# A change to a kernel

A Trainium2 kernel in raw Bass. Each change is traced through the code before it is run; then its result is given, and at the end why.

## The inputs

From the reference program:

~~~python
kernel_name = 'mk_vit_tower_cls_d4_tok_img768_r4_821ad7'
~~~

The reference program's inputs, by name, type and shape:

~~~text
x: float32 [32, 3, 112, 112]
cls_tok: float32 [1, 1, 192]
L0_tok_ln_weight: float32 [3840]
L0_tok_ln_bias: float32 [3840]
L0_tok_proj_weight: float32 [192, 3840]
L0_tok_proj_bias: float32 [192]
L0_attn_A_log: float32 [192, 16]
L0_attn_D_param: float32 [192]
L0_attn_W_bc: float32 [192, 32]
L0_attn_W_dt: float32 [192, 48]
L0_attn_W_dtp: float32 [48, 192]
L0_attn_b_dt: float32 [192]
L0_attn_rms_scale: float32 [192]
L0_ffn_enc_w: float32 [192, 64]
L0_ffn_enc_b: float32 [64]
L0_ffn_sw_w: float32 [64, 8]
L0_ffn_sw_b: float32 [8]
L0_ffn_w1: float32 [8, 192, 64]
L0_ffn_b1: float32 [8, 64]
L0_ffn_w2: float32 [8, 64, 192]
L0_ffn_b2: float32 [8, 192]
L1_attn_Wq: float32 [192, 192]
L1_attn_bq: float32 [192]
L1_attn_Wk: float32 [192, 192]
L1_attn_bk: float32 [192]
L1_attn_Wv: float32 [192, 192]
L1_attn_bv: float32 [192]
L1_ffn_ln1_g: float32 [192]
L1_ffn_ln1_b: float32 [192]
L1_ffn_qkv_w: float32 [576, 192]
L1_ffn_proj_w: float32 [192, 192]
L1_ffn_proj_b: float32 [192]
L1_ffn_ln2_g: float32 [192]
L1_ffn_ln2_b: float32 [192]
L1_ffn_gate_w: float32 [8, 192]
L1_ffn_gate_b: float32 [8]
L1_ffn_w1: float32 [8, 768, 192]
L1_ffn_b1: float32 [8, 768]
L1_ffn_w2: float32 [8, 192, 768]
L1_ffn_b2: float32 [8, 192]
L2_attn_Wq: float32 [192, 192]
L2_attn_bq: float32 [192]
L2_attn_Wkv: float32 [192, 384]
L2_attn_bkv: float32 [384]
L2_attn_Wproj: float32 [192, 192]
L2_attn_bproj: float32 [192]
L2_attn_scale: float32 [1, 12, 1, 1]
L2_ffn_w_router: float32 [192, 8]
L2_ffn_wi: float32 [8, 192, 768]
L2_ffn_wo: float32 [8, 768, 192]
L3_attn_g_mamba: float32 [192]
L3_attn_w_in: float32 [192, 768]
L3_attn_conv_w: float32 [384, 4]
L3_attn_conv_b: float32 [384]
L3_attn_w_xproj: float32 [384, 33]
L3_attn_w_dt: float32 [1, 384]
L3_attn_b_dt: float32 [384]
L3_attn_A_log: float32 [384, 16]
L3_attn_D_skip: float32 [384]
L3_attn_w_out: float32 [384, 192]
L3_attn_g_moe: float32 [192]
L3_attn_w_router: float32 [192, 8]
L3_attn_g_exp: float32 [8, 192]
L3_attn_w1: float32 [8, 192, 768]
L3_attn_w3: float32 [8, 192, 768]
L3_attn_w2: float32 [8, 768, 192]
L3_ffn_router_w: float32 [16, 192]
L3_ffn_w1: float32 [16, 768, 192]
L3_ffn_v1: float32 [16, 768, 192]
L3_ffn_w2: float32 [16, 192, 768]
~~~

## The kernel

This version passes the check below. Parts that the changes do not touch are left out, as marked.

~~~python
import math
from contextlib import ExitStack, contextmanager
import numpy as np
import concourse.bass as bass
from concourse import mybir
F32 = mybir.dt.float32
BF16 = mybir.dt.bfloat16
ALU = mybir.AluOpType
ACT = mybir.ActivationFunctionType
AX = mybir.AxisListType
IMAGES, SEQ, DIM = 32, 50, 192
TOKENS = IMAGES * SEQ
# ... lines 13 to 15 left out
CHUNK = 4 * TILE
# ... lines 17 to 27 left out
        self.engine, self.sem, self.done, self.offset = engine, sem, 0, None
# ... lines 29 to 38 left out
class Tower:
# ... lines 40 to 45 left out
        self.bank = [stack.enter_context(nc.psum_tensor(f"bank{i}", [128, 512], F32)) for i in range(8)]
# ... lines 47 to 55 left out
    def sbuf(self, name, shape, stack=None, dtype=F32):
        self.tensors += 1
        return (stack or self.stack).enter_context(self.nc.sbuf_tensor(f"{name}_{self.tensors}", shape, dtype))
    def sem(self, name, lasting=False):
        self.sems += 1
        stack = self.stack if lasting else self.new
        sem = stack.enter_context(self.nc.semaphore(f"{name}_{self.sems}"))
        if not lasting:
            self.mine.append(sem)
        return sem
# ... lines 66 to 217 left out
def normalise(t, src, eps, *, keep=None, centred=True, gain=None, bias=None, feature_major=True):
    nc = t.nc
    DEPTH = 4
    with ExitStack() as st:
# ... lines 222 to 229 left out
        with t.block() as block:
# ... lines 231 to 272 left out
            def _(act):
                act.wait_ge(var_done, 1)
                nc.scalar.activation(sd[:, 1, :], sd[:, 0, :], ACT.Sqrt).then_inc(root_done, 1)
                if feature_major:
                    act.sem_inc(copied, DEPTH)
                    with act.Fori(0, TILES // DEPTH) as i:
                        for u in range(DEPTH):
                            act.wait_ge(turned, DEPTH * (i + 1) + u + 1)
                            at = bass.ds(TILE * (DEPTH * i + u), TILE)
                            from_psum = t.bank[u][0:HALF, 0:2 * TILE].rearrange("p (k n) -> p k n", k=2)
                            if gain is None:
                                act.sem_inc(t.passed, 1)
                                nc.scalar.activation(t.xT[0:HALF, :, at], from_psum, ACT.Identity).then_inc(copied, 1)
                            else:
                                for k in range(2):
                                    act.sem_inc(t.passed, 1)
                                    last = nc.scalar.activation(
                                        t.xT[0:HALF, k:k + 1, at], from_psum[:, k:k + 1, :], ACT.Identity,
                                        scale=gain[0:HALF, k:k + 1], bias=bias[0:HALF, k:k + 1] if bias is not None else 0.0)
                                last.then_inc(copied, 1)
            @block.tensor
            def _(pe):
                if feature_major:
                    pe.sem_inc(turned, DEPTH)
                    with pe.Fori(0, TILES // DEPTH) as i:
                        for u in range(DEPTH):
                            pe.wait_ge(scaled, DEPTH * i + u + 1)
                            pe.wait_ge(copied, DEPTH * i + u + 1)
                            for k in range(2):
                                last = nc.tensor.transpose(t.bank[u][0:HALF, TILE * k:TILE * (k + 1)],
                                                           xs[:, u, HALF * k:HALF * (k + 1)], ident[0:TILE, 0:TILE])
                            last.then_inc(turned, 1)
def softplus(t, z):
    nc = t.nc
    SPAN = 2 * TILE
    SPANS = TOKENS // SPAN
    parts, groups = z.shape[0], z.shape[1]
    with ExitStack() as st:
        e, w, l, d = (t.sbuf(n, [parts, 2, groups, SPAN], st) for n in ("sp_e", "sp_w", "sp_ln", "sp_d"))
        abs_done, exp_done, w_done, ln_done = t.sem("abs_done"), t.sem("exp_done"), t.sem("w_done"), t.sem("ln_done")
        inv_done, step, merged, out_done = t.sem("inv_done"), t.sem("step"), t.sem("merged"), t.sem("out_done")
        with t.block() as block:
            @block.scalar
            def _(act):
                def exponential(c):
                    act.wait_ge(out_done, c + 1)
                    at = slice(SPAN * c, SPAN * (c + 1))
                    nc.scalar.activation(d[:, c % 2], z[:, :, at], ACT.Abs).then_inc(abs_done, 1)
                    act.wait_ge(abs_done, c + 1)
                    nc.scalar.activation(e[:, c % 2], d[:, c % 2], ACT.Exp, scale=-1.0).then_inc(exp_done, 1)
                nc.scalar.preload_act_table_set("natural_log_exp_and_others")
                exponential(0)
                for c in range(SPANS):
                    if c + 1 < SPANS:
                        exponential(c + 1)
                    act.wait_ge(w_done, c + 1)
                    nc.scalar.activation(l[:, c % 2], w[:, c % 2], ACT.Ln).then_inc(ln_done, 1)
                    act.wait_ge(ln_done, c + 1)
                    act.wait_ge(step, 2 * c + 1)
                    nc.scalar.activation(w[:, c % 2], l[:, c % 2], ACT.Exp, scale=-1.0).then_inc(inv_done, 1)
            @block.vector
            def _(dve):
                def widen(c):
                    dve.wait_ge(exp_done, c + 1)
                    v = c % 2
                    nc.vector.tensor_scalar(w[:, v], e[:, v], 1.0, None, ALU.add).then_inc(w_done, 1)
                    dve.wait_ge(w_done, c + 1)
                    nc.vector.scalar_tensor_tensor(d[:, v], w[:, v], -1.0, e[:, v], ALU.add, ALU.subtract).then_inc(step, 1)
                dve.sem_inc(out_done, 2)
                widen(0)
                for c in range(SPANS):
                    v = c % 2
                    zc = z[:, :, SPAN * c:SPAN * (c + 1)]
                    dve.wait_ge(inv_done, c + 1)
                    nc.vector.tensor_tensor(d[:, v], d[:, v], w[:, v], ALU.mult).then_inc(step, 1)
                    if c + 1 < SPANS:
                        widen(c + 1)
                    dve.wait_ge(step, 2 * c + 2)
                    nc.vector.tensor_tensor(l[:, v], l[:, v], d[:, v], ALU.subtract).then_inc(merged, 1)
                    dve.wait_ge(merged, c + 1)
                    nc.vector.scalar_tensor_tensor(zc, zc, 0.0, l[:, v], ALU.max, ALU.add).then_inc(out_done, 1)
STATES = 16
def scan(t, u, rate, coef, bc, direct, gain, y, bilinear):
    nc = t.nc
    parts, groups = u.shape[0], u.shape[1]
# ... lines 358 to 363 stand in the diff
        with ExitStack() as inner:
            rest = t.sbuf("rest", [2 * STATES, TOKENS], inner)
            part = t.sbuf("part", [2 * STATES, TOKENS], inner, BF16)
            step = t.sem("step")
            with t.block() as block:
                @block.vector
                def _(dve):
                    one = Steps(dve, step)
                    nc.vector.tensor_copy(select[:], t.w["select"][:])
                    one(nc.vector.tensor_copy(thirds[0:2 * STATES, :], bc[0:2 * STATES, :]))
                    one(nc.vector.tensor_tensor(rest[:], bc[0:2 * STATES, :], thirds[0:2 * STATES, :], ALU.subtract))
                    one(nc.vector.tensor_copy(part[:], rest[:]))
                    nc.vector.tensor_copy(thirds[2 * STATES:4 * STATES, :], part[:])
                    one(nc.vector.tensor_tensor(rest[:], rest[:], part[:], ALU.subtract))
                    nc.vector.tensor_copy(thirds[4 * STATES:6 * STATES, :], rest[:])
        den_done, r_done, a_done, w1_done = t.sem("den_done"), t.sem("r_done"), t.sem("a_done"), t.sem("w1_done")
        w2_done, s_done, g_done, summed = t.sem("w2_done"), t.sem("s_done"), t.sem("g_done"), t.sem("summed")
        b_spread, spread, y_done, a_zero = t.sem("b_spread"), t.sem("spread"), t.sem("y_done"), t.sem("a_zero")
        w2, s, g_ = (t.sbuf(n, [parts, SLOTS, CHUNK], st) for n in ("w2", "s", "g"))
        if bilinear:
# ... lines 384 to 390 stand in the diff
            bankA, bankB, bankC, acc = (t.bank[1], t.bank[7]), t.bank[0:1], t.bank[2:4], t.bank[4:7]
        decays = [b[0:parts, 0:CHUNK] for b in bankA]
        ident = t.w["ident"]
        with t.block() as block:
            @block.tensor
            def _(pe):
                pe.sem_inc(summed, SLOTS)
                with pe.Fori(0, CHUNKS) as c:
                    at = bass.ds(CHUNK * c, CHUNK)
                    def sum_states(j):
# ... lines 401 to 407 stand in the diff
                        return nc.tensor.matmul(bank[0:parts, 0:CHUNK], select[:, row:row + 1].to_broadcast([6 * STATES, parts]),
                                                thirds[:, at], start=True, stop=True)
                    def spread_b(n):
                        if bilinear:
                            pe.wait_ge(w2_done, c * jobs + (n - 1) * groups + SLOTS)
                        else:
                            pe.wait_ge(b_copied, c * STATES + n + 2)
                        pe.sem_inc(t.passed, 1)
                        spread_row(bankB[n % len(bankB)], n).then_inc(b_spread, 1)
                    spread_b(0)
# ... lines 418 to 424 stand in the diff
                            for g in range(groups):
                                sum_states((n - 1) * groups + g)
                    for g in range(groups):
                        sum_states((STATES - 1) * groups + g)
            @block.scalar
            def _(act):
                act.wait_ge(a_zero, 1)
                for sem in (den_done, r_done, a_done):
# ... lines 433 to 438 stand in the diff
                    def logarithm(j):
                        n, g = divmod(j, groups)
                        act.wait_ge(r_done, c * jobs + j + 1)
                        act.sem_inc(t.passed, 1)
                        nc.scalar.activation(den[:, j % SLOTS, :], rate[:, g, at], ACT.Ln,
                                             scale=coef[:, g, n:n + 1], bias=1.0).then_inc(den_done, 1)
                    def invert(j):
                        act.wait_ge(den_done, c * jobs + j + 1 + SLOTS)
                        act.wait_ge(a_done, c * jobs + j + 1)
                        act.wait_ge(w1_done, c * jobs + j + 1)
                        nc.scalar.activation(r[:, j % SLOTS, :], den[:, j % SLOTS, :], ACT.Exp, scale=-1.0).then_inc(r_done, 1)
                    def decay(j):
                        n, g = divmod(j, groups)
                        act.wait_ge(s_done, c * jobs + j + 1 + SLOTS - DECAYS)
                        rest = decays[j % DECAYS].rearrange("p (b t) -> p b t", t=SEQ)[:, :, 1:SEQ]
                        if bilinear:
                            act.wait_ge(r_done, c * jobs + j + 1 + SLOTS)
                            nc.scalar.activation(rest, r[:, j % SLOTS, :].rearrange("p (b t) -> p b t", t=SEQ)[:, :, 1:SEQ],
                                                 ACT.Identity, scale=2.0, bias=t.w["minus_one"][0:parts, :]).then_inc(a_done, 1)
                        else:
                            act.sem_inc(t.passed, 1)
                            nc.scalar.activation(rest, rate[:, g, at].rearrange("p (b t) -> p b t", t=SEQ)[:, :, 1:SEQ],
                                                 ACT.Exp, scale=coef[:, g, n:n + 1]).then_inc(a_done, 1)
                    if bilinear:
                        for j in range(jobs + 2):
                            if j < jobs:
                                logarithm(j)
                            if 0 < j <= jobs:
                                invert(j - 1)
                            if j >= 2:
                                decay(j - 2)
                    else:
                        def copy_b(n):
# ... lines 472 to 479 stand in the diff
            @block.gpsimd
            def _(pool):
                if bilinear:
                    pool.sem_inc(w1_done, SLOTS)
                    with pool.Fori(0, CHUNKS) as c:
                        at = bass.ds(CHUNK * c, CHUNK)
                        for j in range(jobs):
                            pool.wait_ge(r_done, c * jobs + j + 1 + SLOTS)
                            pool.wait_ge(w2_done, c * jobs + j + 1)
                            pool.sem_inc(t.passed, 1)
                            nc.gpsimd.tensor_tensor(w1[:, j % SLOTS, :], u[:, j % groups, at], r[:, j % SLOTS, :],
# ... lines 491 to 498 stand in the diff
                            pool.wait_ge(b_copied, c * STATES + n + 3)
# ... lines 500 to 505 stand in the diff
                nc.vector.memset(decays[1], 0.0).then_inc(a_zero, 1)
                for sem in (w2_done, s_done, g_done):
                    dve.sem_inc(sem, SLOTS)
                dve.sem_inc(y_done, 1)
                with dve.Fori(0, CHUNKS) as c:
                    at = bass.ds(CHUNK * c, CHUNK)
                    def weigh(j):
                        dve.wait_ge(w1_done, c * jobs + j + 1 + SLOTS)
                        dve.wait_ge(b_spread, c * STATES + j // groups + 1)
                        nc.vector.tensor_tensor(w2[:, j % SLOTS, :], w1[:, j % SLOTS, :], bankB[j // groups % 2][0:parts, 0:CHUNK],
                                                ALU.mult).then_inc(w2_done, 1)
                    def recur(j):
                        if bilinear:
                            dve.wait_ge(w2_done, c * jobs + j + 1 + SLOTS)
# ... lines 520 to 525 stand in the diff
                        dve.wait_ge(s_done, c * jobs + j + 1 + SLOTS)
                        dve.wait_ge(spread, c * STATES + j // groups + 1)
                        nc.vector.tensor_tensor(g_[:, j % SLOTS, :], s[:, j % SLOTS, :],
                                                bankC[(j // groups) % 2][0:parts, 0:CHUNK], ALU.mult).then_inc(g_done, 1)
                    for j in range(jobs):
                        dve.wait_ge(summed, c * jobs + j + 1)
                        if bilinear:
# ... lines 533 to 543 stand in the diff
                                                              acc[g][0:parts, 0:CHUNK], ALU.mult, ALU.add)
                    last.then_inc(y_done, 1)
def add_back(t, y, dst, weights=None):
    nc = t.nc
    parts, groups = y.shape[0], y.shape[1]
    with ExitStack() as st:
        ys = t.sbuf("ys", [parts, 2, groups, TILE], st)
        staged, turned, added = t.sem("staged"), t.sem("turned"), t.sem("added")
        with t.block() as block:
            @block.scalar
            def _(act):
                with act.Fori(0, TILES // 2) as i:
                    for v in range(2):
                        act.wait_ge(turned, 2 * i + v + 1)
                        act.sem_inc(t.passed, 1)
                        nc.scalar.activation(ys[:, v], y[:, :, bass.ds(TILE * (2 * i + v), TILE)],
                                             ACT.Identity).then_inc(staged, 1)
            @block.tensor
            def _(pe):
                pe.sem_inc(turned, 2)
                with pe.Fori(0, TILES // 2) as i:
                    for v in range(2):
                        pe.wait_ge(staged, 2 * i + v + 1)
                        pe.wait_ge(added, 2 * i + v + 1)
                        for g in range(groups):
                            if weights is None:
                                last = nc.tensor.transpose(t.bank[v][0:TILE, parts * g:parts * (g + 1)], ys[:, v, g, :],
                                                           t.w["ident"][0:parts, 0:parts])
                            else:
                                last = nc.tensor.matmul(t.bank[v][0:TILE, 0:DIM], ys[:, v, g, :], weights(g, i),
                                                        start=(g == 0), stop=(g == groups - 1))
                        last.then_inc(turned, 1)
            @block.vector
            def _(dve):
                dve.sem_inc(added, 2)
                with dve.Fori(0, TILES // 2) as i:
                    for v in range(2):
                        dve.wait_ge(turned, 2 * i + v + 3)
                        tile = dst[:, bass.ds(2 * i + v, 1), :]
                        nc.vector.tensor_tensor(tile, tile, t.bank[v][0:TILE, 0:DIM].unsqueeze(1), ALU.add).then_inc(added, 1)
CLAMP_LO, CLAMP_HI = 0.0001, 10.0
CENTRE, REACH = (CLAMP_HI + CLAMP_LO) / 2.0, (CLAMP_HI - CLAMP_LO) / 2.0
RANK = 48
def layer0_mixer(t):
    nc, w = t.nc, t.w
    normalise(t, t.h, 1e-5)
    with ExitStack() as st:
        bc = t.sbuf("bc", [2 * STATES, TOKENS], st)
        rate = t.sbuf("rate", [HALF, 2, TOKENS], st)
        u = t.sbuf("u", [HALF, 2, TOKENS], st)
        coef = t.sbuf("coef", [HALF, 2, STATES], st)
        low = t.sbuf("low", [RANK, TOKENS], st)
        mult, low_done, up, biased, coef_done = t.sem("mult"), t.sem("low_done"), t.sem("up"), t.sem("biased"), t.sem("coef_done")
        with t.block() as block:
            @block.tensor
            def _(pe):
                pe.sem_inc(low_done, 1)
                pe.sem_inc(biased, 1)
                with pe.Fori(0, CHUNKS) as c:
                    at = bass.ds(CHUNK * c, CHUNK)
                    pe.wait_ge(low_done, 2 * c + 1)
                    for k in range(2):
                        nc.tensor.matmul(t.bank[0][0:2 * STATES, 0:CHUNK], w["L0_W_bc"][:, k, :], t.xT[0:HALF, k, at],
                                         start=(k == 0), stop=(k == 1))
                    for k in range(2):
                        last = nc.tensor.matmul(t.bank[1][0:RANK, 0:CHUNK], w["L0_W_dt"][:, k, :], t.xT[0:HALF, k, at],
                                                start=(k == 0), stop=(k == 1))
                    last.then_inc(mult, 1)
                    pe.wait_ge(low_done, 2 * c + 3)
                    pe.wait_ge(biased, 2 * c + 1)
                    for k in range(2):
                        last = nc.tensor.matmul(t.bank[2 + k][0:HALF, 0:CHUNK], w["L0_W_dtp"][:, HALF * k:HALF * (k + 1)],
                                                low[:, at], start=True, stop=True)
                    last.then_inc(up, 1)
            @block.scalar
            def _(act):
                act.sem_inc(t.passed, 1)
                nc.scalar.activation(coef[:], w["L0_A_log"][:], ACT.Exp).then_inc(coef_done, 1)
                with act.Fori(0, CHUNKS) as c:
                    at = bass.ds(CHUNK * c, CHUNK)
                    act.wait_ge(mult, c + 1)
                    act.sem_inc(t.passed, 1)
                    nc.scalar.activation(bc[:, at], t.bank[0][0:2 * STATES, 0:CHUNK], ACT.Identity).then_inc(low_done, 1)
                    act.sem_inc(t.passed, 1)
                    nc.scalar.activation(low[:, at], t.bank[1][0:RANK, 0:CHUNK], ACT.Identity).then_inc(low_done, 1)
# ... lines 629 to 639 left out
        with ExitStack() as inner:
# ... lines 641 to 643 left out
            scaled, tanh_done, clamped, rooted, summed = t.sem("scaled"), t.sem("tanh_done"), t.sem("clamped"), t.sem("rooted"), t.sem("summed")
            with t.block() as block:
# ... lines 646 to 669 left out
                def _(dve):
                    for k in range(2):
                        xk = t.xT[0:HALF, k, 0:TOKENS].rearrange("p (b t) -> p b t", t=SEQ)
                        uk = u[:, k, :].rearrange("p (b t) -> p b t", t=SEQ)
                        nc.vector.tensor_tensor(uk[:, :, 1:SEQ], xk[:, :, 1:SEQ], xk[:, :, 0:SEQ - 1], ALU.add).then_inc(summed, 1)
                        nc.vector.tensor_copy(uk[:, :, 0:1], xk[:, :, 0:1]).then_inc(summed, 1)
# ... lines 676 to 689 left out
                    dve.wait_ge(summed, 4)
                    nc.vector.scalar_tensor_tensor(flat(u[:]), flat(u[:]), 0.5, flat(sq[:]), ALU.mult, ALU.mult)
        y = rate
        scan(t, u, rate, coef, bc, t.xT, w["L0_D"], y, bilinear=True)
        add_back(t, y, t.h)
def route(t, lhs, gate, experts, picks, masks=None, weights=None, total=None, probs=None):
    nc = t.nc
    size = [TILE, TILES, experts]
    with ExitStack() as st:
# ... lines 699 to 702 left out
        spread = lambda v: v[:].unsqueeze(2).to_broadcast(size)
        first = t.w["first"][0:TILE, 0:experts].unsqueeze(1).to_broadcast(size)
        with t.block() as block:
# ... lines 706 to 717 left out
            def _(dve):
# ... lines 719 to 722 left out
                nc.vector.tensor_tensor(own[:], logits[:], spread(top), ALU.subtract).then_inc(shifted, 1)
                for j in range(picks):
# ... lines 725 to 728 left out
                    one(nc.vector.tensor_tensor(eq[:], logits[:], spread(top), ALU.is_equal))
                    one(nc.vector.tensor_tensor(eq[:], eq[:], first, ALU.mult))
                    one(nc.vector.tensor_reduce(best[:], eq[:], AX.X, ALU.max))
                    one(nc.vector.tensor_tensor(mask[:], eq[:], spread(best), ALU.is_equal))
# ... lines 733 to 740 left out
                if probs is not None:
                    one(nc.vector.tensor_tensor(probs[:], ex[:], spread(total), ALU.mult))
                if weights is not None:
# ... lines 744 to 746 left out
                    one(nc.vector.tensor_tensor(weights[:], ex[:], spread(top), ALU.mult))
def turn(t, src, dst):
# ... lines 749 to 751 left out
    with t.block() as block:
# ... lines 753 to 758 left out
        def _(act):
            for c in range(CHUNKS):
                act.wait_ge(turned, 4 * c + 4)
                nc.scalar.activation(dst[:, CHUNK * c:CHUNK * (c + 1)], t.bank[c][0:n, 0:CHUNK], ACT.Identity)
L0_CODE, L0_EXPERTS = 64, 8
L0_GROUPS = L0_CODE * L0_EXPERTS // 128
def layer0_ffn(t):
    nc, w = t.nc, t.w
    normalise(t, t.h, 1e-5)
    with ExitStack() as st:
# ... lines 769 to 775 left out
        with t.block() as block:
# ... lines 777 to 787 left out
            def _(act):
                for c in range(CHUNKS):
                    act.wait_ge(encoded, c + 1)
                    nc.scalar.activation(code[0:L0_CODE, CHUNK * c:CHUNK * (c + 1)], t.bank[c][0:L0_CODE, 0:CHUNK],
                                         ACT.Identity).then_inc(code_done, 1)
# ... lines 793 to 800 left out
        up_done, act_done, spread, pick_done, down, added = (
            t.sem(n) for n in ("up_done", "act_done", "spread", "pick_done", "down", "added"))
        G = L0_GROUPS
        with t.block() as block:
            @block.tensor
            def _(pe):
                pe.sem_inc(down, 4)
                with pe.Fori(0, CHUNKS) as c:
# ... lines 809 to 815 left out
                    for m in range(G):
                        pe.wait_ge(pick_done, c * G + m + 3)
                        pe.sem_inc(t.passed, 1)
                        nc.tensor.matmul(t.bank[4 + m % 2][:, 0:CHUNK], w["L0_pair"][:, m, :], gate[:, 0, at],
                                         start=True, stop=True).then_inc(spread, 1)
# ... lines 821 to 838 left out
            def _(dve):
                dve.sem_inc(pick_done, G)
                dve.sem_inc(added, 2)
                with dve.Fori(0, CHUNKS) as c:
                    dve.wait_ge(down, 4 * c + 4)
                    for m in range(G):
                        dve.wait_ge(act_done, c * G + m + 1 + G)
                        dve.wait_ge(spread, c * G + m + 1)
# ... lines 847 to 853 left out
def layer1_mixer(t):
    nc, w = t.nc, t.w
    normalise(t, t.h, 1e-5)
    with ExitStack() as st:
# ... lines 858 to 869 left out
        with t.block() as block:
# ... lines 871 to 908 left out
            def _(act):
                nc.scalar.preload_act_table(ACT.Exp)
                with act.Fori(0, TILES // 2) as i:
                    n = lambda u: 2 * i + u + 1
                    for u in range(2):
                        act.wait_ge(projected, n(u) + 2)
                        nc.scalar.activation(qk[:, u], bankP[u][0:HALF, 0:4 * TILE].rearrange("p (m n) -> p m n", m=4),
                                             ACT.Identity).then_inc(qk_done, 1)
# ... lines 917 to 920 left out
                    for u in range(2):
                        act.wait_ge(turned, n(u))
                        nc.scalar.activation(pT[:, u, :], bankP[u][0:TILE, 0:TILE], ACT.Identity).then_inc(pT_done, 1)
# ... lines 924 to 947 left out
def heads_attention(t, wqkv, wproj, dst, unit):
    nc, w = t.nc, t.w
    GROUPS = HEADS // 4
    with ExitStack() as st:
# ... lines 952 to 962 left out
        names = ("zeroed", "ones_done", "staged", "projected", "squared", "summed", "logged", "rooted", "q_done", "v_done", "turned", "qkT_done",
                 "scored", "masked", "max_done", "shifted", "exp_done", "probs_turned", "pT_done", "weighed",
                 "a_done", "a_turned", "aT_done", "out_done", "added", "step", "front_step")
        (zeroed, ones_done, staged, projected, squared, summed, logged, rooted, q_done, v_done, turned, qkT_done, scored, masked, max_done,
# ... lines 967 to 971 left out
        with t.block() as block:
# ... lines 973 to 1067 left out
            def _(act):
# ... lines 1069 to 1074 left out
                def root(n, v):
                    if unit:
                        act.wait_ge(summed, n + 1)
# ... lines 1078 to 1080 left out
                def take_qkT(n, v):
                    act.wait_ge(turned, n + 1)
                    for half in range(2):
                        last = nc.scalar.activation(qkT[:, v, GROUPS * half:GROUPS * (half + 1), :],
                                                    bankT[half][:, 0:GROUPS * TILE].rearrange("p (g n) -> p g n", g=GROUPS),
                                                    ACT.Identity)
# ... lines 1087 to 1097 left out
                with act.Fori(0, TILES // 2) as i:
                    for u in range(2):
# ... lines 1100 to 1102 left out
                        for g in range(GROUPS):
                            act.wait_ge(probs_turned, 3 * n + g + 1)
                            nc.scalar.activation(pT[:, 4 * g:4 * g + 4, :], bankS[g][0:TILE, 0:4 * TILE].rearrange("p (j n) -> p j n", j=4),
                                                 ACT.Identity).then_inc(pT_done, 1)
# ... lines 1107 to 1109 left out
                        nc.scalar.activation(aT[0:HALF, u], bankO[0:HALF, DIM:DIM + 2 * TILE].rearrange("p (k n) -> p k n", k=2),
                                             ACT.Identity).then_inc(aT_done, 1)
                        exponents(n + 1, 1 - u)
            @block.vector
            def _(dve):
# ... lines 1115 to 1119 left out
                def lengths(n, v):
                    if unit:
# ... lines 1122 to 1125 left out
                        nc.vector.tensor_scalar(norm[:, v, 0, :], norm[:, v, 2, :], 1e-24, None, ALU.max).then_inc(summed, 1)
# ... lines 1127 to 1201 left out
def experts(t, name, src, dst, masks, share, count, func, gated, norm=None, own_gain=False, out=None):
# ... lines 1203 to 1213 left out
    with ExitStack() as st:
# ... lines 1215 to 1248 left out
        with t.block() as block:
# ... lines 1250 to 1307 left out
                nc.tensor.matmul(rank, w["before"], flat(taken[:]), start=True, stop=True)
# ... lines 1309 to 1367 left out
            def _(act):
                for g in range(TILES // 4):
                    at = slice(KT * g, KT * (g + 1))
                    act.wait_ge(column_done, g + 1)
                    nc.scalar.activation(numbers[:, at, 0, :], in_column[:, at, :], ACT.Identity, scale=w["number"][0:TILE, :])
                    for i in range(4 * g, 4 * g + 4):
                        at = slice(K * i, K * (i + 1))
                        last = nc.scalar.activation(numbers[:, at, 1, :], in_column[:, at, :], ACT.Identity, scale=float(i))
                    last.then_inc(numbers_done, 1)
                def take_xT(v, b):
# ... lines 1378 to 1382 left out
                    else:
                        nc.scalar.activation(xT[:, v].rearrange("p k n -> p (k n)"), bankX[:], ACT.Identity).then_inc(xT_done, 1)
                        return
                    for k in range(2):
                        last = nc.scalar.activation(xT[:, v, k, :], bankX[:, BLOCK * k:BLOCK * (k + 1)], ACT.Identity,
# ... lines 1388 to 1523 left out
def layer2_ffn(t):
# ... lines 1525 to 1528 left out
    with ExitStack() as st:
        combine = t.sbuf("combine", [128, E // 2, TOKENS], st)
        taken = t.sbuf("taken", [HALF, 2, E, GROUPS2, SLOTS2], st)
        with ExitStack() as inner:
# ... lines 1533 to 1569 left out
            with t.block() as block:
# ... lines 1571 to 1614 left out
                def _(act):
                    act.sem_inc(taken_done, 1)
                    act.sem_inc(combine_done, 2)
                    with act.Fori(0, GROUPS2) as g:
                        for k in range(2):
                            act.wait_ge(filled, g + 2)
                            act.sem_inc(t.passed, 1)
                            nc.scalar.activation(taken[:, k, :, bass.ds(g, 1), :].rearrange("p e g c -> p e (g c)"),
                                                 t.bank[k][0:HALF, :].rearrange("p (e c) -> p e c", e=E), ACT.Identity).then_inc(taken_done, 1)
                        for u in range(2):
                            act.wait_ge(turned, 2 * g + u + 3)
                            act.sem_inc(t.passed, 1)
                            nc.scalar.activation(combine[:, :, bass.ds(TILE * (2 * g + u), TILE)],
                                                 t.bank[2 + u][:, 0:4 * TILE].rearrange("p (b n) -> p b n", n=TILE),
                                                 ACT.Identity).then_inc(combine_done, 1)
# ... lines 1630 to 1700 left out
def layer3_mixer(t):
# ... lines 1702 to 1705 left out
    with ExitStack() as st:
        xc, sz, rate, u = (t.sbuf(n, [128, G, TOKENS], st) for n in ("xc", "sz", "rate3", "u3"))
        bc = t.sbuf("bc3", [2 * STATES + 1, TOKENS], st)
        coef = t.sbuf("coef3", [128, G, STATES], st)
        with ExitStack() as inner:
# ... lines 1711 to 1713 left out
            with t.block() as block:
                @block.tensor
                def _(pe):
                    pe.sem_inc(rate_done, G)
                    with pe.Fori(0, CHUNKS) as c:
# ... lines 1719 to 1726 left out
                        for g in range(G):
                            last = nc.tensor.matmul(t.bank[6][0:2 * STATES + 1, 0:CHUNK], w["L3_xproj"][:, g, :], xc[:, g, at],
# ... lines 1729 to 1737 left out
                def _(act):
                    nc.scalar.preload_act_table(ACT.Silu)
                    with act.Fori(0, CHUNKS) as c:
                        at = bass.ds(CHUNK * c, CHUNK)
                        for g in range(G):
                            act.wait_ge(up, 2 * G * c + g + 1)
                            nc.scalar.activation(xs[:, g, :], t.bank[g][:, 0:CHUNK], ACT.Identity).then_inc(xs_done, 1)
# ... lines 1745 to 1753 left out
                        nc.scalar.activation(bc[:, at], t.bank[6][0:2 * STATES + 1, 0:CHUNK], ACT.Identity).then_inc(bc_done, 1)
# ... lines 1755 to 1789 left out
        scan(t, u, rate, coef, bc, xc, w["L3_D"], xc, bilinear=False)
# ... lines 1791 to 1795 left out
    with ExitStack() as st:
# ... lines 1797 to 1808 left out
        summed = t.sem("summed")
        with t.block() as block:
            @block.vector
            def _(dve):
                nc.vector.tensor_reduce(whole[:], share[:], AX.X, ALU.add).then_inc(summed, 1)
                dve.wait_ge(summed, 1)
# ... lines 1815 to 1846 left out
def columns(v, parts=HALF):
    return np.ascontiguousarray(v.reshape(-1, parts).T)
def stacked(parts):
    return np.ascontiguousarray(np.stack(parts))
# ... lines 1851 to 1866 left out
def layout(inputs):
# ... lines 1868 to 1894 left out
    a["c_select"] = np.tile(np.eye(2 * STATES, dtype=np.float32), (3, 1))
# ... lines 1896 to 1946 left out
    a["c_L3_dt"] = np.concatenate([np.zeros((2 * STATES, INNER), np.float32), f["L3_attn_w_dt"]])
# ... lines 1948 to 1978 left out
~~~

## The check

Each version is built for the chip and then run in the instruction-level simulator with its race detector on. The run must end, and the outputs must be finite and agree with the reference within bounds. A version can fail by a data race, a semaphore race, a deadlock, NaN or inf, wrong values, a read of memory that it has not written, or a refusal by the build. The simulator fills memory that was never written with NaN and refuses most reads of bytes that still belong to an earlier tile.

## Change 1, to the kernel above

~~~diff
--- before.py
+++ after.py
@@ -358,6 +358,11 @@
     jobs = STATES * groups
     SLOTS = 4
     DECAYS = 2
+    EVERY = 4
+    by_pool = lambda j: not bilinear and j % EVERY == EVERY - 1
+    pool_reads = lambda j: 0 if bilinear else j // EVERY
+    reads = lambda j: j - pool_reads(j)
+    copies = lambda n: sum(by_pool(groups * i + g) for i in range(n) for g in range(groups)) if n >= 0 else -1
     with ExitStack() as st:
         thirds = t.sbuf("thirds", [6 * STATES, TOKENS], st, BF16)
         select = t.sbuf("select", [6 * STATES, 2 * STATES], st, BF16)
@@ -384,7 +389,8 @@
             den, r, w1 = (t.sbuf(n, [parts, SLOTS, CHUNK], st) for n in ("den", "r", "w1"))
         else:
             spreadB = t.sbuf("spreadB", [parts, 2, CHUNK], st)
-            b_copied, bu_done = t.sem("b_copied"), t.sem("bu_done")
+            spreadC = t.sbuf("spreadC", [parts, 2, CHUNK], st)
+            b_copied, bu_done, c_copied, far_done = t.sem("b_copied"), t.sem("bu_done"), t.sem("c_copied"), t.sem("far_done")
         if bilinear:
             bankA, bankB, bankC, acc = t.bank[6:8], t.bank[0:2], t.bank[2:4], t.bank[4:6]
         else:
@@ -401,7 +407,10 @@
                         n, g = divmod(j, groups)
                         if j == 0:
                             pe.wait_ge(y_done, c + 1)
-                        pe.wait_ge(g_done, c * jobs + j + 1 + SLOTS)
+                        if by_pool(j):
+                            pe.wait_ge(far_done, c * pool_reads(jobs) + pool_reads(j) + 3)
+                        else:
+                            pe.wait_ge(g_done, c * reads(jobs) + reads(j) + 1 + SLOTS)
                         nc.tensor.matmul(acc[g][0:parts, 0:CHUNK], ident[0:parts, 0:parts], g_[:, j % SLOTS, :],
                                          start=(n == 0), stop=(n == STATES - 1)).then_inc(summed, 1)
                     def spread_row(bank, row):
@@ -418,7 +427,9 @@
                     for n in range(STATES):
                         if n + 1 < STATES:
                             spread_b(n + 1)
-                        pe.wait_ge(g_done, c * jobs + (n - 1) * groups + SLOTS)
+                        pe.wait_ge(g_done, c * reads(jobs) + reads((n - 1) * groups) + SLOTS)
+                        if not bilinear:
+                            pe.wait_ge(c_copied, c * copies(STATES) + copies(n - 1) + 2)
                         pe.sem_inc(t.passed, 1)
                         spread_row(bankC[n % 2], STATES + n).then_inc(spread, 1)
                         if n:
@@ -433,6 +444,7 @@
                     act.sem_inc(sem, SLOTS)
                 if not bilinear:
                     act.sem_inc(b_copied, 2)
+                    act.sem_inc(c_copied, 2)
                 nc.scalar.preload_act_table_set("natural_log_exp_and_others")
                 with act.Fori(0, CHUNKS) as c:
                     at = bass.ds(CHUNK * c, CHUNK)
@@ -472,8 +484,14 @@
                             act.wait_ge(b_spread, c * STATES + n + 1)
                             act.wait_ge(bu_done, c * jobs + (n - 1) * groups + groups + 1)
                             nc.scalar.activation(spreadB[:, n % 2, :], bankB[0][0:parts, 0:CHUNK], ACT.Identity).then_inc(b_copied, 1)
+                        def copy_c(n):
+                            act.wait_ge(spread, c * STATES + n + 1)
+                            act.wait_ge(far_done, c * pool_reads(jobs) + pool_reads((n - 1) * groups) + 2)
+                            nc.scalar.activation(spreadC[:, n % 2, :], bankC[n % 2][0:parts, 0:CHUNK], ACT.Identity).then_inc(c_copied, 1)
                         copy_b(0)
                         for j in range(jobs):
+                            if (j + 1) % groups == 0 and copies(j // groups + 1) > copies(j // groups):
+                                copy_c(j // groups)
                             if (j + 1) % groups == 0 and j + 1 < jobs:
                                 copy_b((j + 1) // groups)
                             decay(j)
@@ -491,8 +509,15 @@
                                                     ALU.mult).then_inc(w1_done, 1)
                 else:
                     pool.sem_inc(bu_done, groups + 1)
+                    pool.sem_inc(far_done, 2)
                     with pool.Fori(0, CHUNKS) as c:
                         at = bass.ds(CHUNK * c, CHUNK)
+                        def read_far(j):
+                            pool.wait_ge(s_done, c * jobs + j + 1 + SLOTS)
+                            pool.wait_ge(c_copied, c * copies(STATES) + copies(j // groups) + 3)
+                            pool.wait_ge(summed, c * jobs + j + 1)
+                            nc.gpsimd.tensor_tensor(g_[:, j % SLOTS, :], s[:, j % SLOTS, :], spreadC[:, j // groups % 2, :],
+                                                    ALU.mult).then_inc(far_done, 1)
                         for j in range(jobs):
                             n, g = divmod(j, groups)
                             pool.wait_ge(s_done, c * jobs + j + 1)
@@ -500,6 +525,9 @@
                             pool.sem_inc(t.passed, 1)
                             nc.gpsimd.tensor_tensor(w2[:, j % SLOTS, :], u[:, g, at], spreadB[:, n % 2, :],
                                                     ALU.mult).then_inc(bu_done, 1)
+                            if j >= EVERY and by_pool(j - EVERY):
+                                read_far(j - EVERY)
+                        read_far(jobs - 1)
             @block.vector
             def _(dve):
                 nc.vector.memset(decays[0], 0.0)
@@ -520,6 +548,8 @@
                         else:
                             dve.wait_ge(bu_done, c * jobs + j + 2 + groups)
                         dve.wait_ge(a_done, c * jobs + j + 1 + SLOTS)
+                        if by_pool(j):
+                            dve.wait_ge(far_done, c * pool_reads(jobs) + pool_reads(j) + 2)
                         nc.vector.tensor_tensor_scan(s[:, j % SLOTS, :], decays[j % DECAYS],
                                                      w2[:, j % SLOTS, :], 0.0, ALU.mult, ALU.add).then_inc(s_done, 1)
                     def read(j):
@@ -533,11 +563,12 @@
                             weigh(j)
                         if not bilinear:
                             recur(j)
-                        if j:
+                        if j and not by_pool(j - 1):
                             read(j - 1)
                         if bilinear:
                             recur(j)
-                    read(jobs - 1)
+                    if not by_pool(jobs - 1):
+                        read(jobs - 1)
                     dve.wait_ge(summed, c * jobs + jobs + SLOTS)
                     for g in range(groups):
                         last = nc.vector.scalar_tensor_tensor(y[:, g, at], direct[0:parts, g, at], gain[0:parts, g:g + 1],
~~~

### Trace

1. Hunks in order.
 - Head of `scan`: `EVERY`, `by_pool`, `pool_reads`, `reads`, `copies`, all index arithmetic.
 - Buffers: `spreadC` [parts, 2, CHUNK] and semaphores `c_copied`, `far_done`, in the non-bilinear branch.
 - `sum_states`: the PE wait is split between `far_done` and `g_done`.
 - C row spread: the `g_done` wait is recounted, and a `c_copied` wait guards `bankC`.
 - ACT: `c_copied` starts at 2; `copy_c` moves `bankC[n % 2]` to `spreadC[:, n % 2]`.
 - Pool: `far_done` starts at 2; `read_far` writes `g_` from `s` and `spreadC`.
 - DVE: `recur` gains a `far_done` wait; `read` is skipped for Pool jobs.

2. Numbers. In the non-bilinear case `acc` is `t.bank[4:7]`, three banks, consistent with groups = 3 and jobs = 48. Pool jobs are 3, 7, ..., 47, so always slot 3. `pool_reads(48)` = 12 and `reads(48)` = 36. Does `copies` count states or jobs? It counts Pool jobs, but three consecutive jobs hold at most one with j % 4 == 3, so the two agree: states 0, 4, 8, 12 have none, and `copies(16)` = 12. ACT issues `copy_c` exactly where `copies` grows, which is 12 times.

3. The bilinear call. `by_pool` is False, `pool_reads` is 0 and `reads(j)` is j, so every old wait value returns. The new semaphores are used only under `not bilinear` or `by_pool`, so no undefined name is reached.

4. `g_done` and `far_done` at PE. Job 0 waits for g_done 5, the initial 4 plus one read. Job 3 waits for far_done 3, the initial 2 plus one. Job 4 has `reads(4)` = 3 and waits for 8, the fourth DVE read, which is job 4 itself. Job 47 waits for far_done 11 + 3 = 14, the twelfth Pool read. In chunk 1, job 0 waits for 36 + 5. All counts fit.

5. Can PE overwrite `bankC` too early? Row n needs states up to n-2 consumed. For n = 2, `reads(3)` + 4 = 7, the reads of jobs 0 to 2. For n = 3, `reads(6)` = 5, so jobs 0, 1, 2, 4, 5, and `copies(2)` + 2 = 3 means `copy_c(1)` is done. For n = 0 in chunk 1, `reads(-3)` = -3 + 1 = -2 gives 38; 34 reads belong to jobs below 45, plus 4, so state 14 is consumed. `copies(-1)` = -1 gives 12 - 1 + 2 = 13, or eleven copies, which covers state 14. The overwrite is closed.

6. `spreadC` reuse. `copy_c(n)` waits far_done for `pool_reads((n - 1) * groups) + 2`. For n = 3 that is `pool_reads(6)` + 2 = 3, the read of job 3 in state 1, the last user of that half. For n = 1 and 2 in chunk 1 the value is 14, all of chunk 0. The Pool read of job 3 waits c_copied for `copies(1)` + 3 = 3, the first copy; job 47 waits for 11 + 3 = 14. Every read follows its write.

7. Slot 3 of `s` and `g_`. `read_far(j)` waits for scan j, and summed at j+1 means sum j-4 has released `g_`. `recur(7)` waits far_done 1 + 2 = 3, so Pool has read `s` of job 3. In chunk 1, `recur(3)` waits for 14. Slots 0 to 2 keep DVE as their only reader. `w2` still waits on the scan four jobs earlier. These reuses are ordered.

8. Does Pool's late read make a cycle? DVE at j = 7 waits summed 8, so sum 3, so `read_far(3)`, which follows w2(7). That needs scan 3 (done) and the B copy of state 2. ACT makes it at j = 5 after `copy_c(1)`; `copy_c(1)` needs C row 1 and far_done 2, both available. The earlier decay(4) needs only scan 2. PE sends B row 3 after `copy_b(2)`, then C row 2 after reads 0 to 2, then reaches sum 3. The chain resolves.

9. A middle trip with the longer reach: DVE at j = 15 waits for sum 11, so `read_far(11)`, after w2(15), which needs `copy_b(5)`. ACT reaches it at j = 14 after decay(13), needing scan 11, already issued at j = 11. B row 5 leaves PE in iteration n = 4, before the sums of state 3. `copy_c(3)` at j = 11 needs far_done 3, already met.

10. The last trip: at j = 47 sum 43 needs `read_far(43)`, issued after w2(47), which needs scan 43. `copy_c(15)` needs far_done 10 + 2, met by job 39. `read_far(47)` then needs scan 47 and sum 43. The loop adds eleven `read_far` calls and the trailing one makes twelve. No cycle appears.

11. Operand legality. `read_far` takes `s`, `spreadC` and `g_`, all SBUF, so GpSimd touches no PSUM. `copy_c` is an fp32 ACT read of PSUM, like `copy_b`. Its addresses are static, as are those of `read_far`. `spreadC` is two chunks per partition; the full SBUF total cannot be formed from the printed lines.

12. Who else reads `bankC[n % 2]` while ACT copies it? DVE's `read(4)` reads `bankC[1]` after scan 4, which needs decay(4). ACT issues `copy_c(1)` after decay(4) and waits only on `spread` and `far_done`. Nothing orders the two reads. The Trainium skill's PSUM page says two engines on one bank and quadrant collide, reads against reads included, on silicon. Both accesses only read, though, so no value depends on their order, and a conflict needing a write is absent. Whether the simulator's detector flags two reads is not settled by the printed lines.

13. Semaphore races: `far_done` grows only from Pool and `c_copied` only from ACT, each with one initial increment ahead of its in-order series. Several engines wait, but thresholds are monotone. No competing increment is present.

14. Weighing. The counts, slot reuse and progress all close. The riskiest new access is `copy_c` on `bankC`: its overwrite is closed by `pe.wait_ge(c_copied, c * copies(STATES) + copies(n - 1) + 2)`, while its overlap with DVE reads is a read pair. The forecast is a pass, with a reported bank conflict as the leading alternative.

Verdict before the run: it passes the check (chance of passing: 68 in 100).

### Result

The version failed with a data race.

~~~text
PsumBankConflict: PSUM bank conflict (core 0): DVE READ(bank2) and the earlier Activation READ(bank2) both use PSUM bank 2, partitions 0-31, and nothing orders them: the earlier instruction is Activation instruction #1412 and engine DVE is only synchronized with Activation instructions through #1411.
Prior Instruction I-10980 : ACT Activation wait:S[far_done_339]>=R[Activation_tmp_10954] out=[dt.float32@spreadC_212_set:[[800, 128], [1, 400]]] in=[dt.float32@bank2_set:[[512, 128], [1, 400]], 0, 1, 0] func=ActivationFunctionType.Identity  update:S[c_copied_338]++1
Current Instruction I-11825 : DVE TensorTensor wait:S[spread_333]>=R[DVE_tmp_11822] out=[dt.float32@g_210_set+800:[[1600, 128], [1, 400]]] in=[dt.float32@s_209_set+800:[[1600, 128], [1, 400]], dt.float32@bank2_set:[[512, 128], [1, 400]]] op=AluOpType.mult  update:S[g_done_330]++1
~~~

## Trying a fix

Step 12 already found this unordered read pair on `bankC`. In the message, `bank2` is `bankC[0]`, and `g_` and `s` at +800 are slot 2, which fits `read(6)` against `copy_c(2)`: ACT #1412 directly follows `decay(7)`, the last ACT work that DVE awaits. `copy_c` must wait for `read(groups * n)`.

~~~diff
--- before.py
+++ after.py
@@ -487,4 +487,5 @@
                         def copy_c(n):
                             act.wait_ge(spread, c * STATES + n + 1)
+                            act.wait_ge(g_done, c * reads(jobs) + reads(n * groups + 1) + SLOTS)
                             act.wait_ge(far_done, c * pool_reads(jobs) + pool_reads((n - 1) * groups) + 2)
                             nc.scalar.activation(spreadC[:, n % 2, :], bankC[n % 2][0:parts, 0:CHUNK], ACT.Identity).then_inc(c_copied, 1)
~~~

For state 2 the wait is reads(7) + 4 = 10, which counts `read(6)`. `read(8)` already follows `recur(9)`, whose decay comes after `copy_c(2)`; generally the second and third reads are ordered this way. The new risk is a cycle, but `read(3n)` needs only decays through 3n+1, sums through 3n-2 and copies through state n-1, all ahead of `copy_c(n)`. A hidden second fault remains possible, so a pass is likely, not certain. Chance of passing: 87 in 100.

The patched version passed the check.

The run confirms that the new `g_done` wait orders the pair; it was not run on a chip. The patch cures the fault and gives up the overlap of the copy, and of the ACT work behind it, with the first read. "`copy_c` must wait for `read(groups * n)`" is too strong: DVE could wait for the copy instead, and in states 1, 5, 9 and 13 Pool does that job. The try's list of what `read(3n)` needs is also inexact. Its wait on `summed` reaches only sum 3n-3, and `recur(3n+1)` before it also needs `copy_b(n)`. ACT issues that copy at j = 3n-1, ahead of `copy_c(n)`, so the argument against a cycle stands.

## Why change 1 failed

The deciding rule, in the message and on the Trainium skill's PSUM page, is that two engines may not use one bank and quadrant unordered, reads against reads included. Before the change DVE was the one reader of `bankC`, and PE's `g_done` wait kept the next row behind its reads. The page measures collisions and wrong data for overlapping ScalarE and VectorE reads, so a chip would be harmed when the two overlap (not run).

The trace in hindsight. Step 12 found the unordered readers, then dismissed them. It stated that reads against reads collide and closed with "Both accesses only read, though, so no value depends on their order, and a conflict needing a write is absent." That contradicts the page it had just cited, on which colliding readers mostly get wrong data. Treating the detector as unsettled carried the error into step 14's pass.

Its example was also wrong. `read(4)` follows `recur(5)` on DVE, and `recur(5)` waits for decay(5), which ACT issues after `copy_c(1)`; that pair is ordered. So the try's "Step 12 already found this unordered read pair" holds only for the two engines and `bankC`, not for the pair in the message. The exposed read is the first job of a state when DVE reads it and the state has a copy. Following the printed order "`recur(j)`, then `read(j - 1)`" through state 2 would have shown this. The patched version adds a wait that covers that read; in states 1, 5, 9 and 13, where Pool has the first job, the same wait is not needed for this fault. The counts in steps 4 to 10 that the argument uses recount correctly.

To carry over. When a change adds a second engine reading a PSUM bank, order it against every other engine's accesses to that bank and quadrant, and check each pair for each position of the job within its state; two reads count as a conflict.
